# A change to a kernel

A Trainium2 kernel in raw Bass. Each change is traced through the code before it is run; then its result is given, and at the end why.

## The kernel

This version passes the check below. Lines that stand in the diff are not repeated here, as marked.

~~~python
from contextlib import ExitStack
import concourse.bass as bass
from concourse import mybir
ALU = mybir.AluOpType
ACT = mybir.ActivationFunctionType
AX = mybir.AxisListType
F32 = mybir.dt.float32
F32R = mybir.dt.float32r
BF16 = mybir.dt.bfloat16
P = 128
BANK = 512
# ... lines 12 to 23 stand in the diff
    x: bass.AP,
    cond: bass.AP,
    w_q: bass.AP,
    b_q: bass.AP,
    w_v: bass.AP,
    b_v: bass.AP,
    w_fc: bass.AP,
    w_proj: bass.AP,
    out: bass.AP,
):
    BATCHES, N, D = x.shape
    Q = cond.shape[1]
    H = w_fc.shape[0]
    GROUPS = BATCHES * N // BANK
    TT = BANK // P
    KD = D // P
    KQ = Q // P
# ... lines 41 to 47 stand in the diff
        return (w_proj[2 * a * P:2 * (a + 1) * P, c * BANK:(c + 1) * BANK].rearrange("(i p) h -> p i h", p=P),
# ... lines 49 to 64 stand in the diff
        def sb(name, shape, dt):
            return ctx.enter_context(nc.sbuf_tensor(name, shape, dt))
        def psum(name, shape, dt):
            return ctx.enter_context(nc.psum_tensor(name, shape, dt))
        def sem(name):
            return ctx.enter_context(nc.semaphore(name))
        sum_mat = sb("sum_mat", [P, P], F32)
        ident_b = sb("ident_b", [P, P], BF16)
        ident_f = sb("ident_f", [P, P], F32)
        ones = sb("ones", [P, 1], F32)
        cond_sb = sb("cond_sb", [BATCHES, Q], F32)
        cond_t = sb("cond_t", [P, KQ, BATCHES], F32)
        bq_t = sb("bq_t", [P, KD], F32)
        bv_t = sb("bv_t", [P, KD], F32)
# ... lines 79 to 118 stand in the diff
        cond_loaded = sem("cond_loaded")
        wq_loaded = sem("wq_loaded")
        bias_loaded = sem("bias_loaded")
        wv_loaded = [sem(f"wv_loaded{i}") for i in range(2)]
        x0_loaded = [sem(f"x0_loaded{t}") for t in range(TT)]
        x_loaded = sem("x_loaded")
        res_loaded = sem("res_loaded")
        raw_loaded = [sem(f"raw_loaded{i}") for i in range(RAW_RING)]
        condt_done = sem("condt_done")
        condt_ready = sem("condt_ready")
        q_done = sem("q_done")
        q_ready = sem("q_ready")
        xt_done = sem("xt_done")
        summed = sem("summed")
        x1_ready = sem("x1_ready")
        h0_done = sem("h0_done")
        h0_relued = sem("h0_relued")
        h0_hi_done = sem("h0_hi_done")
        h0_split = sem("h0_split")
        abs_ready = sem("abs_ready")
# ... lines 139 to 148 stand in the diff
        relued = sem("relued")
        y_ready = sem("y_ready")
        sq_ready = sem("sq_ready")
        sq_added = sem("sq_added")
        hi_done = sem("hi_done")
        split = sem("split")
        projected = sem("projected")
        tile_summed = sem("tile_summed")
        sq_summed = sem("sq_summed")
        mean_ready = sem("mean_ready")
# ... lines 159 to 185 stand in the diff
                wait(sp, sign_ready, i - RAW_RING + 1)
                sp.dma_start(raw[:, i % RAW_RING, :].rearrange("p (i w) -> p i w", i=2), PAIRS[i][0]
# ... lines 188 to 294 stand in the diff
                pe.wait_ge(sq_added, HJ * (g + 1))
# ... lines 296 to 330 stand in the diff
                last = pe.transpose(ps_acc[:, 0, k * BATCHES:(k + 1) * BATCHES], cond_sb[:, k * P:(k + 1) * P],
# ... lines 332 to 420 stand in the diff
                dve.tensor_tensor(rsq[:], rstd0[:], rstd0[:], ALU.mult).then_inc(newton, 1)
                dve.wait_ge(newton, 3 * g + 2)
                dve.scalar_tensor_tensor(out=half[:], in0=mean_sq[:], scalar=-0.5, in1=rsq[:], op0=ALU.mult,
                                         op1=ALU.mult).then_inc(newton, 1)
# ... lines 425 to 558 stand in the diff
            act.activation(root[:, 0:1], ones[:], ACT.Sqrt)
# ... lines 560 to 602 stand in the diff
            pool.memset(ones[:], 1.0).then_inc(cleared, 1)
            pool.wait_ge(cleared, 4)
            for b in range(P // N):
                pool.memset(sum_mat[b * N:(b + 1) * N, b * N:(b + 1) * N], 1.0).then_inc(cleared, 1)
            pool.wait_ge(cleared, 4 + P // N)
            pool.affine_select(out=sum_mat[:], in_=sum_mat[:], compare_op=ALU.not_equal, fill=float(N + 1), base=0,
                               pattern=[[-1, P]], channel_multiplier=1).then_inc(cleared, 1)
            pool.affine_select(out=ident_b[:], in_=ident_b[:], compare_op=ALU.not_equal, fill=1.0, base=0,
                               pattern=[[-1, P]], channel_multiplier=1).then_inc(cleared, 1)
            pool.affine_select(out=ident_f[:], in_=ident_f[:], compare_op=ALU.not_equal, fill=1.0, base=0,
# ... lines 613 to 627 stand in the diff
    import numpy as _np
    import concourse.bacc as _bacc
    from concourse import mybir as _mybir
    from concourse.bass_utils import run_bass_kernel_spmd as _run
    nc = _bacc.Bacc("TRN2", target_bir_lowering=False, num_devices=1)
    arrays, args = {}, []
    for name in _INS:
        a = _np.ascontiguousarray(inputs[name])
        arrays[f"in_{name}_dram"] = a
        args.append(nc.dram_tensor(f"in_{name}_dram", a.shape, _mybir.dt.from_np(a.dtype), kind="ExternalInput").ap())
    for i, (shape, dtype) in enumerate(_OUTS):
        dt = _mybir.dt.from_np(_np.dtype(dtype))
        args.append(nc.dram_tensor(f"out_{i}_dram", shape, dt, kind="ExternalOutput").ap())
    adaln_ffn(nc, *args)
    r = _run(nc, [arrays], core_ids=[0])
    return r.results[0]["out_0_dram"]
~~~

## The check

Each version is built for the chip and then run in the instruction-level simulator with its race detector on. The run must end, and the outputs must be finite and agree with the reference within bounds. A version can fail by a data race, a semaphore race, a deadlock, NaN or inf, wrong values, a read of memory that it has not written, or a refusal by the build. The simulator fills memory that was never written with NaN and refuses most reads of bytes that still belong to an earlier tile. The race detector takes semaphore waits and drains, with what follows from them, as order. Queue order serves between TensorE's matmuls and transposes, except in the row-tile case below; on another engine it does not order a compute instruction's write after an earlier compute instruction's read, whatever the distance. It also counts as data races, when nothing orders them, two engines on one PSUM bank and 32-partition quadrant, reads included; two matmuls from different row tiles of one tiling mode into one bank and quadrant; and two Pool instructions in which different Q7 cores both read or both write the same 16 partitions, the cores being counted from each operand's start partition. A wait on an engine's compute instruction covers its earlier compute instructions. Most reads of SBUF or PSUM bytes last written under another tensor's name are refused, padding included.

## Change 1, to the kernel above

~~~diff
--- before.py
+++ after.py
@@ -12,12 +12,15 @@
 TERN_GROUP = 64
 MIN_SCALE = 1e-8
 RMS_EPS = 2.0 ** -23
+RAW_RING = 2
+READ_RING = 3
 RING = 2
-SQ_RING = 4
-RAW_RING = 4
+ACC_RING = 3
+SQ_RING = 2
+AHEAD = 2
 WARM_UP = 12
 def wait(engine, semaphore, count):
-    if not isinstance(count, int) or count > 0:
+    if count > 0:
         engine.wait_ge(semaphore, count)
 def adaln_ffn(
     nc: bass.Bass,
@@ -41,7 +44,9 @@
     HJ = H // P
     GB = BANK // N
     SG = 2 * BANK // TERN_GROUP
-    assert D == BANK and GROUPS > 2 and TT == 4 and KD == 4
+    UNITS = GROUPS * KD
+    TILES = GROUPS * HJ
+    assert D == BANK and GROUPS == 4 and TT == 4 and KD == 4
     def fc_pair(a):
         return w_fc[2 * a * P:2 * (a + 1) * P, :].rearrange("(i p) d -> p i d", p=P), 2 * a
     def proj_pair(c, a):
@@ -49,16 +54,14 @@
                 HJ + KD * c + 2 * a)
     PAIRS = []
     for c in range(HJ // TT):
-        PAIRS += [fc_pair(2 * c), proj_pair(c, 0), proj_pair(c, 1), fc_pair(2 * c + 1)]
-    EARLY = 4
-    ON_PE = set(range(EARLY)) | {len(PAIRS) - 1}
-    X_AT, H0_AT = {1: 1, 2: 2, 3: 3}, {4: 0, 6: 1, 8: 2, 10: 3}
-    LATER_X_AT, LATER_H0_AT = {1: 0, 3: 1, 5: 2, 7: 3}, {9: 0, 10: 1, 12: 2, 13: 3}
-    FINISH_AT = {2: 0, 4: 1, 6: 2, 8: 3}
-    def beside(g):
-        return (X_AT, H0_AT) if isinstance(g, int) and g == 0 else (LATER_X_AT, LATER_H0_AT)
+        PAIRS += [fc_pair(2 * c), fc_pair(2 * c + 1), proj_pair(c, 0), proj_pair(c, 1)]
+    def ready_pairs(at):
+        return [first for _, first in PAIRS].index(at // 2 * 2) + 1
+    SUMS_AT = 2
+    STEP_AT_UNIT = {0: 0, 1: 1, 2: 2, 4: 3, 5: 4, 8: 5, 9: 6, 12: 7, 13: 8, 14: 9, 15: 10}
+    STEP_AT_TILE = {0: 11, 2: 12, 4: 13, 6: 14, 8: 15}
     def sums_by_vector(g):
-        return not isinstance(g, int) or g > 1
+        return g > 1
     x_rows = x.rearrange("b n d -> (b n) d").rearrange("(g t p) d -> g p t d", p=P, t=TT)
     out_rows = out.rearrange("b n d -> (b n) d").rearrange("(g t p) d -> g t p d", p=P, t=TT)
     with ExitStack() as ctx:
@@ -79,40 +82,39 @@
         q_t = sb("q_t", [P, KD, BATCHES], F32)
         wv_sb = sb("wv_sb", [P, KD, D], F32)
         x_sb = sb("x_sb", [P, TT, D], F32)
-        x_res = sb("x_res", [P, TT, D], F32)
-        x1_t = sb("x1_t", [P, KD, BANK], F32)
+        x1_t = sb("x1_t", [P, RING, KD, BANK], F32)
         h0_f = sb("h0_f", [P, RING, BANK], F32)
-        h0_hi = sb("h0_hi", [P, KD, RING * BANK], F32R)
-        h0_lo = sb("h0_lo", [P, KD, RING * BANK], F32R)
+        h0_hi = sb("h0_hi", [P, KD, GROUPS * BANK], F32R)
+        h0_lo = sb("h0_lo", [P, KD, GROUPS * BANK], F32R)
         w_t = sb("w_t", [P, 2 * HJ, BANK], F32R)
         raw = sb("raw", [P, RAW_RING, 2 * BANK], F32)
-        w_abs = sb("w_abs", [P, RING, 2 * BANK], BF16)
-        w_sign = sb("w_sign", [P, RING, 2 * BANK], BF16)
-        w_signed = sb("w_signed", [P, RING, 2 * BANK], BF16)
-        w_mask = sb("w_mask", [P, RING, 2 * BANK], BF16)
+        w_abs = sb("w_abs", [P, READ_RING, 2 * BANK], BF16)
+        w_sign = sb("w_sign", [P, READ_RING, 2 * BANK], BF16)
+        w_scale = sb("w_scale", [P, RING, 2 * BANK], BF16)
+        w_mask = sb("w_mask", [P, 2 * BANK], BF16)
         w_tern = sb("w_tern", [P, RING, 2 * BANK], BF16)
         w_turned = sb("w_turned", [P, 2 * TT, P], BF16)
         batch_sum = sb("batch_sum", [P, GB], F32)
         abs_sum = sb("abs_sum", [P, SG], F32)
         scale = sb("scale", [P, RING, SG], BF16)
-        relu_y = sb("relu_y", [P, RING, BANK], F32)
-        y = sb("y", [P, RING, BANK], F32)
-        y_sq = sb("y_sq", [P, SQ_RING, BANK], F32)
         y_hi = sb("y_hi", [P, RING, BANK], F32R)
         y_lo = sb("y_lo", [P, RING, BANK], F32R)
-        sq_acc = sb("sq_acc", [P, BANK], F32)
         mean_sq = sb("mean_sq", [P, TT], F32)
         root = sb("root", [P, TT], F32)
         rstd0 = sb("rstd0", [P, TT], F32)
         rsq = sb("rsq", [P, TT], F32)
         half = sb("half", [P, TT], F32)
         rstd = sb("rstd", [P, TT], F32)
-        o_sb = sb("o_sb", [P, TT, D], F32)
-        wq_sb = o_sb[:, 0:KQ, :]
+        wq_sb = x1_t[:, 1, 0:KQ, :]
+        x_res = x_sb
+        o_sb = x1_t[:, 0]
+        relu_y = x1_t[:, 1, 0:RING, :]
+        y = x1_t[:, 1, RING:2 * RING, :]
+        y_sq = wv_sb[:, 0:SQ_RING, :]
+        sq_acc = wv_sb[:, SQ_RING, :]
         ps_out = psum("ps_out", [P, TT, BANK], F32)
-        ps_acc = psum("ps_acc", [P, RING, BANK], F32)
+        ps_acc = psum("ps_acc", [P, ACC_RING, BANK], F32)
         ps_x = psum("ps_x", [P, BANK], F32)
-        ps_tr = psum("ps_tr", [P, 2 * BANK], BF16)
         ps_sq = ps_x[:, 0:TT]
         consts_ready = sem("consts_ready")
         cleared = sem("cleared")
@@ -139,10 +141,10 @@
         sign_ready = sem("sign_ready")
         sum_ready = sem("sum_ready")
         scale_ready = sem("scale_ready")
+        spread_ready = sem("spread_ready")
         masked = sem("masked")
-        signed = sem("signed")
+        picked = sem("picked")
         tern_ready = sem("tern_ready")
-        tr_done = sem("tr_done")
         turned = sem("turned")
         wt_ready = sem("wt_ready")
         hid_done = sem("hid_done")
@@ -159,27 +161,22 @@
         root_ready = sem("root_ready")
         newton = sem("newton")
         rstd_ready = sem("rstd_ready")
-        even_copied = sem("even_copied")
-        odd_copied = sem("odd_copied")
         finished = sem("finished")
         stored = sem("stored")
         block = ctx.enter_context(nc.Block())
-        def turned_at(i):
-            on_pe = sum(k in ON_PE for k in range(i + 1))
-            return (tr_done, on_pe) if i in ON_PE else (turned, 16 * (i + 1 - on_pe))
-        def rest_of_h0(engine, g, m):
-            cols = bass.ds(g % RING * BANK, BANK)
-            engine.wait_ge(h0_hi_done, KD * g + m + 1)
-            engine.tensor_tensor(h0_lo[:, m, cols], h0_f[:, m % RING, :], h0_hi[:, m, cols], ALU.subtract).then_inc(h0_split, 1)
-        def add_squares(engine, g, j):
-            u = HJ * g + j
-            engine.wait_ge(sq_ready, u + 1)
+        def projected_at(v):
+            g, j = v // HJ, v % HJ
+            return (tile_summed, TT * (g + 1)) if j == HJ - 1 else (projected, (HJ - 1) * g + j + 1)
+        def add_squares(engine, v):
+            g, j = v // HJ, v % HJ
+            engine.wait_ge(sq_ready, v + 1)
             if j == 1:
                 wait(engine, sq_summed, g)
-                engine.tensor_tensor(sq_acc[:], y_sq[:, 0, :], y_sq[:, 1, :], ALU.add).then_inc(sq_added, 2)
+                engine.tensor_tensor(sq_acc[:], y_sq[:, (v - 1) % SQ_RING, :], y_sq[:, v % SQ_RING, :], ALU.add
+                                     ).then_inc(sq_added, 2)
             else:
-                engine.wait_ge(sq_added, u)
-                engine.tensor_tensor(sq_acc[:], sq_acc[:], y_sq[:, j % SQ_RING, :], ALU.add).then_inc(sq_added, 1)
+                engine.wait_ge(sq_added, v)
+                engine.tensor_tensor(sq_acc[:], sq_acc[:], y_sq[:, v % SQ_RING, :], ALU.add).then_inc(sq_added, 1)
         @block.sync
         def _(sp):
             def load_pair(i):
@@ -188,107 +185,109 @@
                              ).then_inc(raw_loaded[i % RAW_RING], 16)
             def turn_pair(i):
                 sp.wait_ge(tern_ready, i + 1)
-                sp.wait_ge(wt_ready, i)
+                wait(sp, wt_ready, i)
                 sp.dma_start_transpose(out=w_turned[:], in_=w_tern[:, i % RING, :]).then_inc(turned, 16)
             def load_wv(i):
                 cols = slice(i * D // 2, (i + 1) * D // 2)
                 sp.dma_start(wv_sb[:, :, cols], w_v[:, cols].rearrange("(k p) d -> p k d", p=P)
                              ).then_inc(wv_loaded[i], 16)
-            def load_x(dst, g, done):
-                sp.dma_start(dst[:], x_rows[bass.ds(g, 1)].rearrange("g p t d -> p (g t) d")).then_inc(done, 16)
+            def load_x(g):
+                sp.wait_ge(xt_done, KD * g)
+                sp.dma_start(x_sb[:], x_rows[g]).then_inc(x_loaded, 16)
+            def load_res(g):
+                if g == 0:
+                    sp.wait_ge(xt_done, KD * GROUPS)
+                else:
+                    sp.wait_ge(finished, TT * g)
+                sp.dma_start(x_res[:], x_rows[g]).then_inc(res_loaded, 16)
             sp.dma_start(cond_sb[:], cond).then_inc(cond_loaded, 16)
             for t in range(TT):
                 if t == TT - 1:
-                    sp.dma_start(wq_sb, w_q.rearrange("(k p) d -> p k d", p=P)).then_inc(wq_loaded, 16)
+                    sp.dma_start(wq_sb[:], w_q.rearrange("(k p) d -> p k d", p=P)).then_inc(wq_loaded, 16)
                 sp.dma_start(x_sb[:, t, :], x_rows[0, :, t, :]).then_inc(x0_loaded[t], 16)
             load_wv(0)
             load_pair(0)
+            load_wv(1)
             load_pair(1)
-            load_wv(1)
-            for i in range(2, RAW_RING + 1):
-                load_pair(i)
-            sp.wait_ge(xt_done, KD)
-            load_x(x_sb, 1, x_loaded)
-            for i in range(RAW_RING + 1, EARLY + RAW_RING):
-                load_pair(i)
-            for i in range(EARLY, len(PAIRS)):
+            load_x(1)
+            for i in range(len(PAIRS)):
                 if i + RAW_RING < len(PAIRS):
                     load_pair(i + RAW_RING)
-                if i not in ON_PE:
-                    turn_pair(i)
-            def store(g):
+                turn_pair(i)
+                if i == 2:
+                    load_x(2)
+                if i == 4:
+                    load_x(3)
+                if i == 7:
+                    load_res(0)
+            for g in range(GROUPS):
                 for t in range(TT):
                     sp.wait_ge(finished, TT * g + t + 1)
-                    sp.dma_start(out_rows[bass.ds(g, 1), t].rearrange("g p d -> p (g d)"), o_sb[:, t, :]
-                                 ).then_inc(stored, 16)
-            load_x(x_res, 0, res_loaded)
-            sp.wait_ge(xt_done, KD * 2)
-            load_x(x_sb, 2, x_loaded)
-            with sp.Fori(1, GROUPS - 2) as g:
-                store(g - 1)
-                load_x(x_res, g, res_loaded)
-                sp.wait_ge(xt_done, KD * (g + 2))
-                load_x(x_sb, g + 2, x_loaded)
-            for g in range(GROUPS - 2, GROUPS):
-                store(g - 1)
-                load_x(x_res, g, res_loaded)
-            store(GROUPS - 1)
+                    sp.dma_start(out_rows[g, t], o_sb[:, t, :]).then_inc(stored, 16)
+                if g + 1 < GROUPS:
+                    load_res(g + 1)
             sp.wait_ge(stored, 16 * TT * GROUPS)
         @block.tensor
         def _(pe):
-            def sum_x_block(t, k, dst):
-                return pe.matmul(dst[:, t * P:(t + 1) * P], x_sb[:, t, k * P:(k + 1) * P], sum_mat[:], start=True, stop=True)
-            def transpose_x(g, k):
-                if k == 0:
-                    pe.wait_ge(x_loaded, 16 * g)
-                for t in range(TT):
-                    if sums_by_vector(g):
-                        last = pe.transpose(ps_x[:, t * P:(t + 1) * P], x_sb[:, t, k * P:(k + 1) * P], ident_f[:])
-                    else:
-                        last = sum_x_block(t, k, ps_x)
-                last.then_inc(xt_done, 1)
-            def make_h0(g, m, dst):
-                pe.wait_ge(wv_loaded[m // 2], 16)
+            def sum_x_block(t, k):
+                return pe.matmul(ps_out[:, k, t * P:(t + 1) * P], x_sb[:, t, k * P:(k + 1) * P], sum_mat[:],
+                                 start=True, stop=True)
+            def sum_x(g):
+                pe.wait_ge(x_loaded, 16 * g)
+                pe.wait_ge(x1_ready, KD * g)
+                for k in range(KD):
+                    for t in range(TT):
+                        if sums_by_vector(g):
+                            last = pe.transpose(ps_out[:, k, t * P:(t + 1) * P], x_sb[:, t, k * P:(k + 1) * P], ident_f[:])
+                        else:
+                            last = sum_x_block(t, k)
+                    last.then_inc(xt_done, 1)
+            def make_h0(u):
+                g, m = u // KD, u % KD
+                if g == 0:
+                    pe.wait_ge(wv_loaded[m // 2], 16)
+                wait(pe, h0_relued, u - ACC_RING + 1)
                 for k in range(KD):
                     if m == 0:
                         pe.wait_ge(x1_ready, KD * g + k + 1)
-                    last = pe.matmul(dst, wv_sb[:, k, m * P:(m + 1) * P], x1_t[:, k, :],
+                    last = pe.matmul(ps_acc[:, u % ACC_RING, :], wv_sb[:, k, m * P:(m + 1) * P], x1_t[:, g % RING, k, :],
                                      start=(k == 0), stop=(k == KD - 1))
                 last.then_inc(h0_done, 1)
-            def transpose_pair(i):
-                pe.wait_ge(tern_ready, i + 1)
-                wait(pe, wt_ready, i)
-                for b in range(2 * TT):
-                    last = pe.transpose(ps_tr[:, b * P:(b + 1) * P], w_tern[:, i % RING, b * P:(b + 1) * P], ident_b[:])
-                last.then_inc(tr_done, 1)
-            def hidden(g, j):
-                wait(pe, relued, HJ * g + j - RING + 1)
-                if isinstance(g, int) and g == 0 and j % 2 == 0:
-                    pe.wait_ge(wt_ready, [at for _, at in PAIRS].index(j) + 1)
+            def hidden(v):
+                g, j = v // HJ, v % HJ
+                if v < ACC_RING:
+                    pe.wait_ge(h0_relued, UNITS + v - ACC_RING + 1)
+                else:
+                    pe.wait_ge(relued, v - ACC_RING + 1)
+                if g == 0 and j % 2 == 0:
+                    pe.wait_ge(wt_ready, ready_pairs(j))
+                if j == 0:
+                    pe.wait_ge(h0_split, KD * (g + 1))
                 for k in range(KD):
-                    if j == 0:
-                        pe.wait_ge(h0_split, KD * g + k + 1)
                     for part in (h0_hi, h0_lo):
-                        last = pe.matmul(ps_acc[:, j % RING, :], w_t[:, j, k * P:(k + 1) * P],
-                                         part[:, k, bass.ds(g % RING * BANK, BANK)],
+                        last = pe.matmul(ps_acc[:, (UNITS + v) % ACC_RING, :], w_t[:, j, k * P:(k + 1) * P],
+                                         part[:, k, g * BANK:(g + 1) * BANK],
                                          start=(k == 0 and part is h0_hi), stop=(k == KD - 1 and part is h0_lo))
                 last.then_inc(hid_done, 1)
-            def project(g, j):
+            def project_tile(v, t):
+                g, j = v // HJ, v % HJ
                 c, i = j // TT, j % TT
-                if isinstance(g, int) and g == 0 and i == 0:
-                    pe.wait_ge(wt_ready, [at for _, at in PAIRS].index(HJ + KD * c + 2) + 1)
-                pe.wait_ge(split, HJ * g + j + 1)
                 w = w_t[:, HJ + KD * c:HJ + KD * (c + 1), i * P:(i + 1) * P]
+                if j == 0:
+                    wait(pe, finished, TT * (g - 1) + t + 1)
+                for part in (y_hi, y_lo):
+                    last = pe.matmul(ps_out[:, t, :], part[:, v % RING, t * P:(t + 1) * P], w,
+                                     start=(j == 0 and part is y_hi), stop=(j == HJ - 1 and part is y_lo))
+                if j == HJ - 1:
+                    last.then_inc(tile_summed, 1)
+                return last
+            def project(v):
+                g, j = v // HJ, v % HJ
+                if g == 0 and j % TT == 0:
+                    pe.wait_ge(wt_ready, ready_pairs(HJ + KD * (j // TT) + 2))
+                pe.wait_ge(split, v + 1)
                 for t in range(TT):
-                    if j == 0:
-                        wait(pe, [even_copied, odd_copied][t % 2], (g - 1) * (TT // 2) + t // 2 + 1)
-                    for part in (y_hi, y_lo):
-                        last = pe.matmul(ps_out[:, t, :], part[:, j % RING, t * P:(t + 1) * P], w,
-                                         start=(j == 0 and part is y_hi), stop=(j == HJ - 1 and part is y_lo))
-                    if j == HJ - 1:
-                        last.then_inc(tile_summed, 1)
-                    if isinstance(g, int) and g == GROUPS - 1 and (j, t) == (HJ - 2, TT // 2):
-                        sum_squares(g)
+                    last = project_tile(v, t)
                 if j < HJ - 1:
                     last.then_inc(projected, 1)
             def sum_squares(g):
@@ -296,35 +295,6 @@
                 for t in range(TT):
                     last = pe.matmul(ps_sq[:, t:t + 1], sq_acc[:, t * P:(t + 1) * P], ones[:], start=True, stop=True)
                 last.then_inc(sq_summed, 1)
-            def group(g, pairs, more):
-                x_at, h0_at = beside(g)
-                for j in range(HJ):
-                    if j + 1 < HJ and (more or j != HJ - 2):
-                        hidden(g, j + 1)
-                    if j == HJ - 3 and not more:
-                        hidden(g, HJ - 1)
-                    if j + 1 == HJ and more:
-                        hidden(g + 1, 0)
-                    if EARLY - 1 + j in pairs and EARLY - 1 + j in ON_PE:
-                        transpose_pair(EARLY - 1 + j)
-                    if j == 0 and not (isinstance(g, int) and g == 0):
-                        pe.wait_ge(h0_relued, KD * (g + 1))
-                        sum_squares(g - 1)
-                    if more and j in x_at:
-                        k = x_at[j]
-                        if k == 0:
-                            wait(pe, mean_ready, g)
-                        else:
-                            pe.wait_ge(x1_ready, KD * (g + 1) + k)
-                        transpose_x(g + 1, k)
-                    if more and j in h0_at:
-                        m = h0_at[j]
-                        if m == 0:
-                            pe.wait_ge(x1_ready, KD * (g + 2))
-                        else:
-                            pe.wait_ge(h0_relued, KD * (g + 1) + m)
-                        make_h0(g + 1, m, ps_x[:])
-                    project(g, j)
             pe.wait_ge(consts_ready, 1)
             pe.wait_ge(cond_loaded, 16)
             for k in range(KQ):
@@ -332,89 +302,91 @@
                                     ident_f[0:BATCHES, 0:BATCHES])
             last.then_inc(condt_done, 1)
             for i in range(WARM_UP):
-                pe.matmul(ps_x[:, 0:P], ident_b[:], ident_b[:], start=True, stop=True)
+                pe.matmul(ps_acc[:, 1, 0:P], ident_b[:], ident_b[:], start=True, stop=True)
             for t in range(TT):
                 if t == TT - 1:
                     pe.wait_ge(condt_ready, 1)
                     pe.wait_ge(wq_loaded, 16)
                     for m in range(KD):
                         for k in range(KQ):
-                            last = pe.matmul(ps_acc[:, 1, m * BATCHES:(m + 1) * BATCHES], wq_sb[:, k, m * P:(m + 1) * P],
+                            last = pe.matmul(ps_x[:, m * BATCHES:(m + 1) * BATCHES], wq_sb[:, k, m * P:(m + 1) * P],
                                              cond_t[:, k, :], start=(k == 0), stop=(k == KQ - 1))
                     last.then_inc(q_done, 1)
                 pe.wait_ge(x0_loaded[t], 16)
                 for k in range(KD):
-                    last = sum_x_block(t, k, ps_out[:, k, :])
+                    last = sum_x_block(t, k)
                     if t == TT - 1:
                         last.then_inc(xt_done, 1)
-            for m in range(KD):
-                wait(pe, h0_relued, m - RING + 1)
-                make_h0(0, m, ps_acc[:, m % RING, :])
-                if m > 1:
-                    transpose_pair(m - 2)
-            transpose_x(1, 0)
-            transpose_pair(EARLY - 2)
-            hidden(0, 0)
-            group(0, range(EARLY - 1, len(PAIRS)), True)
-            with pe.Fori(1, GROUPS - 1) as g:
-                group(g, [], True)
-            group(GROUPS - 1, [], False)
+            for u in range(UNITS):
+                if u % KD == SUMS_AT and u // KD + 1 < GROUPS:
+                    sum_x(u // KD + 1)
+                make_h0(u)
+            for v in range(AHEAD):
+                hidden(v)
+            for v in range(TILES):
+                if v + AHEAD < TILES:
+                    hidden(v + AHEAD)
+                if v % HJ == HJ - 1:
+                    sum_squares(v // HJ)
+                project(v)
         @block.vector
         def _(dve):
-            def scaled(a):
+            def grouped(a):
                 return a.rearrange("p (s w) -> p s w", w=TERN_GROUP)
-            def spread(a):
-                return a.rearrange("p (s o) -> p s o", o=1).to_broadcast([P, SG, TERN_GROUP])
-            def scale_pair(i):
-                r = i % RING
+            def sum_pair(i):
                 dve.wait_ge(abs_ready, i + 1)
-                dve.tensor_reduce(abs_sum[:], scaled(w_abs[:, r, :]), AX.X, ALU.add).then_inc(sum_ready, 1)
+                wait(dve, scale_ready, i)
+                dve.tensor_reduce(abs_sum[:], grouped(w_abs[:, i % READ_RING, :]), AX.X, ALU.add).then_inc(sum_ready, 1)
                 dve.wait_ge(sum_ready, i + 1)
-                wait(dve, signed, i - RING + 1)
-                dve.tensor_scalar(scale[:, r, :], abs_sum[:], 1.0 / TERN_GROUP, MIN_SCALE,
+                wait(dve, spread_ready, i - RING + 1)
+                dve.tensor_scalar(scale[:, i % RING, :], abs_sum[:], 0.5 / TERN_GROUP, MIN_SCALE,
                                   ALU.mult, ALU.max).then_inc(scale_ready, 1)
-                dve.wait_ge(scale_ready, i + 1)
-                dve.scalar_tensor_tensor(out=scaled(w_mask[:, r, :]), in0=scaled(w_abs[:, r, :]), scalar=2.0,
-                                         in1=spread(scale[:, r, :]), op0=ALU.mult, op1=ALU.is_gt).then_inc(masked, 1)
             def ternary_pair(i):
+                dve.wait_ge(spread_ready, i + 1)
+                wait(dve, tern_ready, i)
+                dve.tensor_tensor(w_mask[:], w_abs[:, i % READ_RING, :], w_scale[:, i % RING, :], ALU.is_gt).then_inc(masked, 1)
                 dve.wait_ge(masked, i + 1)
-                dve.wait_ge(signed, i + 1)
-                if i >= RING:
-                    dve.wait_ge(*turned_at(i - RING))
-                dve.tensor_tensor(w_tern[:, i % RING, :], w_mask[:, i % RING, :], w_signed[:, i % RING, :], ALU.mult).then_inc(tern_ready, 1)
-            def scale_x(g, k, src):
+                dve.wait_ge(sign_ready, i + 1)
+                dve.tensor_tensor(w_mask[:], w_mask[:], w_sign[:, i % READ_RING, :], ALU.mult).then_inc(picked, 1)
+                dve.wait_ge(picked, i + 1)
+                wait(dve, turned, 16 * (i - RING + 1))
+                dve.tensor_tensor(w_tern[:, i % RING, :], w_mask[:], w_scale[:, i % RING, :], ALU.mult).then_inc(tern_ready, 1)
+            def step(i):
+                if i + 1 < len(PAIRS):
+                    sum_pair(i + 1)
+                ternary_pair(i)
+            def scale_x(g, k):
                 dve.wait_ge(xt_done, KD * g + k + 1)
-                x1 = x1_t[:, k, :].rearrange("p (b n) -> p b n", n=N)
-                src = src.rearrange("p (b n) -> p b n", n=N)
+                wait(dve, h0_done, KD * (g - 1))
+                x1 = x1_t[:, g % RING, k, :].rearrange("p (b n) -> p b n", n=N)
+                src = ps_out[:, k, :].rearrange("p (b n) -> p b n", n=N)
                 if sums_by_vector(g):
+                    at = 2 * (KD * (g - 2) + k)
+                    wait(dve, summed, at)
                     dve.tensor_reduce(batch_sum[:], src, AX.X, ALU.add).then_inc(summed, 1)
-                    dve.wait_ge(summed, 2 * (KD * (g - 2) + k) + 1)
+                    dve.wait_ge(summed, at + 1)
                     dve.scalar_tensor_tensor(out=x1, in0=src, scalar=float(N),
                                              in1=batch_sum[:].rearrange("p (b o) -> p b o", o=1).to_broadcast([P, GB, N]),
                                              op0=ALU.mult, op1=ALU.add).then_inc(summed, 1)
-                    dve.wait_ge(summed, 2 * (KD * (g - 2) + k) + 2)
+                    dve.wait_ge(summed, at + 2)
                     src = x1
                 dve.tensor_tensor(x1, src,
-                                  q_t[:, k, bass.ds(g * GB, GB)].rearrange("p (b o) -> p b o", o=1).to_broadcast([P, GB, N]),
+                                  q_t[:, k, g * GB:(g + 1) * GB].rearrange("p (b o) -> p b o", o=1).to_broadcast([P, GB, N]),
                                   ALU.mult).then_inc(x1_ready, 1)
-            def round_h0(g, m):
-                cols = bass.ds(g % RING * BANK, BANK)
-                dve.wait_ge(h0_relued, KD * g + m + 1)
-                dve.tensor_copy(h0_hi[:, m, cols], h0_f[:, m % RING, :]).then_inc(h0_hi_done, 1)
-            def split_y(g, j):
-                u = HJ * g + j
-                dve.wait_ge(y_ready, u + 1)
-                if j == 1:
-                    wait(dve, tile_summed, TT * g)
-                else:
-                    wait(dve, projected, (HJ - 1) * g + max(j - RING + 1, 0))
-                dve.tensor_copy(y_hi[:, j % RING, :], y[:, j % RING, :]).then_inc(hi_done, 1)
-                dve.wait_ge(hi_done, u + 1)
-                dve.tensor_tensor(y_lo[:, j % RING, :], y[:, j % RING, :], y_hi[:, j % RING, :], ALU.subtract).then_inc(split, 1)
-            def mean_square(g):
+            def round_h0(u):
+                g, m = u // KD, u % KD
+                dve.wait_ge(h0_relued, u + 1)
+                dve.tensor_copy(h0_hi[:, m, g * BANK:(g + 1) * BANK], h0_f[:, u % RING, :]).then_inc(h0_hi_done, 1)
+            def split_y(v):
+                dve.wait_ge(y_ready, v + 1)
+                if v >= RING:
+                    dve.wait_ge(*projected_at(v - RING))
+                dve.tensor_copy(y_hi[:, v % RING, :], y[:, v % RING, :]).then_inc(hi_done, 1)
+                dve.wait_ge(hi_done, v + 1)
+                dve.tensor_tensor(y_lo[:, v % RING, :], y[:, v % RING, :], y_hi[:, v % RING, :], ALU.subtract).then_inc(split, 1)
+            def inverse_root(g):
                 dve.wait_ge(sq_summed, g + 1)
                 dve.tensor_scalar(mean_sq[:], ps_sq, 1.0 / H, RMS_EPS, ALU.mult, ALU.add).then_inc(mean_ready, 1)
-            def inverse_root(g):
                 dve.wait_ge(root_ready, g + 1)
                 dve.reciprocal(rstd0[:], root[:]).then_inc(newton, 1)
                 dve.wait_ge(newton, 3 * g + 1)
@@ -425,134 +397,85 @@
                 dve.wait_ge(newton, 3 * g + 3)
                 dve.scalar_tensor_tensor(out=rstd[:], in0=half[:], scalar=1.5, in1=rstd0[:], op0=ALU.add,
                                          op1=ALU.mult).then_inc(rstd_ready, 1)
-            def copy_even(g):
-                wait(dve, stored, 16 * TT * g)
-                for t in range(0, TT, 2):
-                    dve.wait_ge(tile_summed, TT * g + t + 1)
-                    dve.tensor_copy(o_sb[:, t, :], ps_out[:, t, :]).then_inc(even_copied, 1)
-            def finish(g, t, sums):
+            def finish(g):
                 dve.wait_ge(rstd_ready, g + 1)
                 dve.wait_ge(res_loaded, 16 * (g + 1))
-                dve.scalar_tensor_tensor(out=o_sb[:, t, :], in0=sums[:, t, :], scalar=rstd[:, t:t + 1],
-                                         in1=x_res[:, t, :], op0=ALU.mult, op1=ALU.add).then_inc(finished, 1)
-            def group(g, pairs, more):
-                x_at, h0_at = beside(g)
-                later = not (isinstance(g, int) and g == 0)
-                for j in range(HJ):
-                    if EARLY + 1 + j in pairs:
-                        scale_pair(EARLY + 1 + j)
-                    if more and j - 1 in h0_at:
-                        round_h0(g + 1, h0_at[j - 1])
-                    if more and j in x_at and not later:
-                        scale_x(g + 1, x_at[j], ps_x[:])
-                    if EARLY + j in pairs:
-                        ternary_pair(EARLY + j)
-                    if j == HJ - 2 and not more:
-                        add_squares(dve, g, HJ - 1)
-                    if j + 1 < HJ:
-                        split_y(g, j + 1)
-                    elif more:
-                        split_y(g + 1, 0)
-                    if later and j == 0:
-                        mean_square(g - 1)
-                    if later and j == 1:
-                        inverse_root(g - 1)
-                    if more and j in x_at and later:
-                        scale_x(g + 1, x_at[j], ps_x[:])
-                    if later and j in FINISH_AT:
-                        t = FINISH_AT[j]
-                        dve.wait_ge([even_copied, odd_copied][t % 2], (g - 1) * (TT // 2) + t // 2 + 1)
-                        finish(g - 1, t, o_sb)
-                if more:
-                    copy_even(g)
+                wait(dve, stored, 16 * TT * g)
+                for t in range(TT):
+                    dve.wait_ge(tile_summed, TT * g + t + 1)
+                    dve.scalar_tensor_tensor(out=o_sb[:, t, :], in0=ps_out[:, t, :], scalar=rstd[:, t:t + 1],
+                                             in1=x_res[:, t, :], op0=ALU.mult, op1=ALU.add).then_inc(finished, 1)
             dve.wait_ge(condt_done, 1)
             dve.tensor_copy(cond_t[:], ps_acc[:, 0, 0:KQ * BATCHES].rearrange("p (k b) -> p k b", k=KQ)).then_inc(condt_ready, 1)
             for k in range(KD):
                 dve.wait_ge(q_ready, k + 1)
-                scale_x(0, k, ps_out[:, k, :])
-            scale_pair(0)
-            for m in range(KD):
-                if m + 1 < EARLY:
-                    scale_pair(m + 1)
-                ternary_pair(m)
-                round_h0(0, m)
-            dve.wait_ge(h0_split, KD - 1)
-            rest_of_h0(dve, 0, KD - 1)
-            scale_pair(EARLY)
-            scale_x(1, 0, ps_x[:])
-            split_y(0, 0)
-            group(0, range(EARLY, len(PAIRS)), True)
-            with dve.Fori(1, GROUPS - 1) as g:
-                group(g, [], True)
-            group(GROUPS - 1, [], False)
-            mean_square(GROUPS - 1)
+                scale_x(0, k)
+            sum_pair(0)
+            for u in range(UNITS):
+                g, m = u // KD, u % KD
+                if u > 0:
+                    round_h0(u - 1)
+                if g + 1 < GROUPS and m >= SUMS_AT:
+                    for k in range(2 * (m - SUMS_AT), 2 * (m - SUMS_AT) + 2):
+                        scale_x(g + 1, k)
+                if u in STEP_AT_UNIT:
+                    step(STEP_AT_UNIT[u])
+            round_h0(UNITS - 1)
+            for v in range(TILES):
+                split_y(v)
+                if v in STEP_AT_TILE:
+                    step(STEP_AT_TILE[v])
+                if v == TILES - 1:
+                    add_squares(dve, v)
+                if v % HJ == AHEAD - 1 and v >= HJ:
+                    inverse_root(v // HJ - 1)
+                    finish(v // HJ - 1)
             inverse_root(GROUPS - 1)
-            dve.wait_ge(stored, 16 * TT * (GROUPS - 1))
-            for t in range(TT):
-                dve.wait_ge(tile_summed, TT * (GROUPS - 1) + t + 1)
-                finish(GROUPS - 1, t, ps_out)
+            finish(GROUPS - 1)
         @block.scalar
         def _(act):
             def read_pair(i):
-                r = i % RING
                 act.wait_ge(raw_loaded[i % RAW_RING], 16 * (i // RAW_RING + 1))
-                wait(act, masked, i - RING + 1)
-                act.activation(w_abs[:, r, :], raw[:, i % RAW_RING, :], ACT.Abs).then_inc(abs_ready, 1)
-                wait(act, signed, i - RING + 1)
-                act.activation(w_sign[:, r, :], raw[:, i % RAW_RING, :], ACT.Sign).then_inc(sign_ready, 1)
+                wait(act, masked, i - READ_RING + 1)
+                act.activation(w_abs[:, i % READ_RING, :], raw[:, i % RAW_RING, :], ACT.Abs, scale=2.0).then_inc(abs_ready, 1)
+                wait(act, picked, i - READ_RING + 1)
+                act.activation(w_sign[:, i % READ_RING, :], raw[:, i % RAW_RING, :], ACT.Sign).then_inc(sign_ready, 1)
+            def spread_pair(i):
+                act.wait_ge(scale_ready, i + 1)
+                wait(act, tern_ready, i - RING + 1)
+                act.activation(w_scale[:, i % RING, :].rearrange("p (s w) -> p s w", w=TERN_GROUP),
+                               scale[:, i % RING, :].rearrange("p (s o) -> p s o", o=1).to_broadcast([P, SG, TERN_GROUP]),
+                               ACT.Copy).then_inc(spread_ready, 1)
             def keep_pair(i):
-                src = ps_tr[:] if i in ON_PE else w_turned[:].rearrange("p b w -> p (b w)")
                 at = PAIRS[i][1]
-                act.wait_ge(*turned_at(i))
-                act.activation(w_t[:, at:at + 2, :].rearrange("p i w -> p (i w)"), src, ACT.Copy).then_inc(wt_ready, 1)
-            def relu_h0(g, m, src):
-                act.wait_ge(h0_done, KD * g + m + 1)
-                wait(act, h0_split, KD * g + m - RING + 1)
-                act.activation(h0_f[:, m % RING, :], src, ACT.Relu, bias=bv_t[:, m:m + 1]).then_inc(h0_relued, 1)
-            def relu_hidden(g, j):
-                act.wait_ge(hid_done, HJ * g + j + 1)
-                act.activation(relu_y[:, j % RING, :], ps_acc[:, j % RING, :], ACT.Relu).then_inc(relued, 1)
-            def square_relu(g, j):
-                u = HJ * g + j
-                act.wait_ge(relued, u + 1)
-                wait(act, split, u - RING + 1)
-                act.activation(y[:, j % RING, :], relu_y[:, j % RING, :], ACT.Square).then_inc(y_ready, 1)
-            def square_y(g, j):
-                u = HJ * g + j
-                act.wait_ge(y_ready, u + 1)
-                wait(act, sq_added, u - SQ_RING + 1)
-                act.activation(y_sq[:, j % SQ_RING, :], y[:, j % RING, :], ACT.Square).then_inc(sq_ready, 1)
+                act.wait_ge(turned, 16 * (i + 1))
+                act.activation(w_t[:, at:at + 2, :].rearrange("p i w -> p (i w)"),
+                               w_turned[:].rearrange("p b w -> p (b w)"), ACT.Copy).then_inc(wt_ready, 1)
+            def step(i):
+                if i + 1 < len(PAIRS):
+                    spread_pair(i + 1)
+                if i + 2 < len(PAIRS):
+                    read_pair(i + 2)
+                if i > 0:
+                    keep_pair(i - 1)
+            def relu_h0(u):
+                m = u % KD
+                act.wait_ge(h0_done, u + 1)
+                wait(act, h0_split, u - RING + 1)
+                act.activation(h0_f[:, u % RING, :], ps_acc[:, u % ACC_RING, :], ACT.Relu, bias=bv_t[:, m:m + 1]
+                               ).then_inc(h0_relued, 1)
+            def hidden_tile(v):
+                act.wait_ge(hid_done, v + 1)
+                act.activation(relu_y[:, v % RING, :], ps_acc[:, (UNITS + v) % ACC_RING, :], ACT.Relu).then_inc(relued, 1)
+                act.wait_ge(relued, v + 1)
+                wait(act, split, v - RING + 1)
+                act.activation(y[:, v % RING, :], relu_y[:, v % RING, :], ACT.Square).then_inc(y_ready, 1)
+                act.wait_ge(y_ready, v + 1)
+                wait(act, sq_added, v - SQ_RING + 1)
+                act.activation(y_sq[:, v % SQ_RING, :], y[:, v % RING, :], ACT.Square).then_inc(sq_ready, 1)
             def take_root(g):
                 act.wait_ge(mean_ready, g + 1)
                 act.activation(root[:], mean_sq[:], ACT.Sqrt).then_inc(root_ready, 1)
-            def copy_odd(g):
-                wait(act, stored, 16 * TT * g)
-                for t in range(1, TT, 2):
-                    act.wait_ge(tile_summed, TT * g + t + 1)
-                    act.activation(o_sb[:, t, :], ps_out[:, t, :], ACT.Copy).then_inc(odd_copied, 1)
-            def group(g, pairs, more):
-                x_at, h0_at = beside(g)
-                for j in range(HJ):
-                    tile = (g, j + 1) if j + 1 < HJ else (g + 1, 0)
-                    last = j + 1 == HJ and not more
-                    if not last:
-                        relu_hidden(*tile)
-                    if EARLY - 1 + j in pairs and EARLY - 1 + j in ON_PE:
-                        keep_pair(EARLY - 1 + j)
-                    if not last:
-                        square_relu(*tile)
-                    if j == 1 and not (isinstance(g, int) and g == 0):
-                        take_root(g - 1)
-                    if not last:
-                        square_y(*tile)
-                    if EARLY - 1 + j in pairs and EARLY - 1 + j not in ON_PE:
-                        keep_pair(EARLY - 1 + j)
-                    if EARLY + 2 + j in pairs:
-                        read_pair(EARLY + 2 + j)
-                    if more and j in h0_at:
-                        relu_h0(g + 1, h0_at[j], ps_x[:])
-                if more:
-                    copy_odd(g)
             act.dma_start(bq_t[:], b_q.rearrange("(m p) -> p m", p=P), allow_slow_non_contiguous=True).then_inc(bias_loaded, 16)
             act.dma_start(bv_t[:], b_v.rearrange("(m p) -> p m", p=P), allow_slow_non_contiguous=True).then_inc(bias_loaded, 16)
             act.wait_ge(consts_ready, 1)
@@ -560,43 +483,33 @@
             act.wait_ge(bias_loaded, 32)
             act.wait_ge(q_done, 1)
             for m in range(KD):
-                act.activation(q_t[:, m, :], ps_acc[:, 1, m * BATCHES:(m + 1) * BATCHES], ACT.Relu,
+                act.activation(q_t[:, m, :], ps_x[:, m * BATCHES:(m + 1) * BATCHES], ACT.Relu,
                                bias=bq_t[:, m:m + 1]).then_inc(q_ready, 1)
             read_pair(0)
-            for m in range(KD):
-                read_pair(m + 1)
-                relu_h0(0, m, ps_acc[:, m % RING, :])
-                if m > 1:
-                    keep_pair(m - 2)
-            read_pair(EARLY + 1)
-            keep_pair(EARLY - 2)
-            relu_hidden(0, 0)
-            square_relu(0, 0)
-            square_y(0, 0)
-            group(0, range(EARLY - 1, len(PAIRS)), True)
-            with act.Fori(1, GROUPS - 1) as g:
-                group(g, [], True)
-            group(GROUPS - 1, [], False)
+            read_pair(1)
+            spread_pair(0)
+            for u in range(UNITS):
+                if u > 0:
+                    relu_h0(u - 1)
+                if u in STEP_AT_UNIT:
+                    step(STEP_AT_UNIT[u])
+            relu_h0(UNITS - 1)
+            for v in range(TILES):
+                hidden_tile(v)
+                if v in STEP_AT_TILE:
+                    step(STEP_AT_TILE[v])
+                if v - 2 in STEP_AT_TILE and STEP_AT_TILE[v - 2] == len(PAIRS) - 1:
+                    keep_pair(len(PAIRS) - 1)
+                if v % HJ == AHEAD - 1 and v >= HJ:
+                    take_root(v // HJ - 1)
             take_root(GROUPS - 1)
         @block.gpsimd
         def _(pool):
-            def sign_pair(i):
-                pool.wait_ge(sign_ready, i + 1)
-                pool.wait_ge(scale_ready, i + 1)
-                wait(pool, tern_ready, i - RING + 1)
-                pool.tensor_tensor(w_signed[:, i % RING, :].rearrange("p (s w) -> p s w", w=TERN_GROUP),
-                                   w_sign[:, i % RING, :].rearrange("p (s w) -> p s w", w=TERN_GROUP),
-                                   scale[:, i % RING, :].rearrange("p (s o) -> p s o", o=1).to_broadcast([P, SG, TERN_GROUP]),
-                                   ALU.mult).then_inc(signed, 1)
-            def group(g, pairs, more):
-                x_at, h0_at = beside(g)
-                for j in range(HJ):
-                    if EARLY + 1 + j in pairs:
-                        sign_pair(EARLY + 1 + j)
-                    if j > 0 and (more or j < HJ - 1):
-                        add_squares(pool, g, j)
-                    if more and j - 1 in h0_at:
-                        rest_of_h0(pool, g + 1, h0_at[j - 1])
+            def rest_of_h0(u):
+                g, m = u // KD, u % KD
+                cols = slice(g * BANK, (g + 1) * BANK)
+                pool.wait_ge(h0_hi_done, u + 1)
+                pool.tensor_tensor(h0_lo[:, m, cols], h0_f[:, u % RING, :], h0_hi[:, m, cols], ALU.subtract).then_inc(h0_split, 1)
             pool.memset(sum_mat[:], 0.0).then_inc(cleared, 1)
             pool.memset(ident_b[:], 0.0).then_inc(cleared, 1)
             pool.memset(ident_f[:], 0.0).then_inc(cleared, 1)
@@ -613,15 +526,11 @@
                                pattern=[[-1, P]], channel_multiplier=1).then_inc(cleared, 1)
             pool.wait_ge(cleared, 7 + P // N)
             pool.nop().then_inc(consts_ready, 1)
-            sign_pair(0)
-            for m in range(KD - 1):
-                sign_pair(m + 1)
-                rest_of_h0(pool, 0, m)
-            sign_pair(EARLY)
-            group(0, range(EARLY, len(PAIRS)), True)
-            with pool.Fori(1, GROUPS - 1) as g:
-                group(g, [], True)
-            group(GROUPS - 1, [], False)
+            for u in range(UNITS):
+                rest_of_h0(u)
+            for v in range(TILES - 1):
+                if v % HJ > 0:
+                    add_squares(pool, v)
 _INS = ['x', 'cond_1024', 'L0_cond_W3', 'L0_cond_b3', 'L0_cond_W2', 'L0_cond_b2', 'L0_ffn_W_fc', 'L0_ffn_W_proj']
 _OUTS = [((32, 64, 512), 'float32')]
 def kernel(**inputs):
~~~

### Trace

1. Hunks in order.
- Constants: RAW_RING 2, READ_RING 3, ACC_RING 3, SQ_RING 2, AHEAD 2.
- PAIRS reordered; step tables. With x (32,64,512): GROUPS 4, KD 4, UNITS 16. The tables end at step 15, so 16 pairs, HJ 16, TILES 64; `cond_1024` gives KQ 8.
- SBUF: h0_hi/h0_lo hold all groups; wq_sb, o_sb, relu_y, y alias x1_t; x_res is x_sb; y_sq, sq_acc alias wv_sb. PSUM: ps_acc 3 banks, ps_tr gone.
- Semaphores: spread_ready, picked added; signed, tr_done, even/odd_copied removed.
- SP: all pairs turned by DMA transpose; new load order.
- PE: all h0 units first, then hidden/project; q moves to ps_x.
- DVE: sum_pair, ternary_pair, finish straight from ps_out.
- ACT: spread_pair, hidden_tile, new step.
- Pool: rest_of_h0 and add_squares only.

2. Is the new wq_sb legal? `wq_sb = x1_t[:, 1, 0:KQ, :]` slices a dimension of size KD = 4. The old line `o_sb[:, 0:KQ, :]` sliced TT = 4 and passed, which conflicts with KQ = 8 from step 1. The name is not a shape: the passing code forces KQ <= 4, so step 1 is corrected and the slice fits.

3. SBUF bytes per partition. h0_hi + h0_lo: 65536. w_t: 32×2048 = 65536. x1_t 16384; wv_sb, x_sb 8192 each; h0_f 4096; raw 8192; w_abs, w_sign 6144 each; w_scale 4096; w_mask 2048; w_tern 4096; w_turned 2048; y_hi, y_lo 4096 each. Running sum: 131072, 147456, 163840, 167936, 176128, 188416, 192512, 194560, 198656, 200704, 208896. Small: sum_mat 512, ident_b 256, ident_f 512, ones 4, cond_sb at most 2048, cond_t 512, q_t 512, biases 32, batch_sum 32, abs_sum 64, scale 64, six stats 96: 4644. Total 213540 against about 208 KiB = 212992, the usable size in the Trainium skill's page SBUF — State Buffer. That is 548 over at Q = 512. At Q = 256 cond_sb and cond_t shrink by 1280, giving 212260, under by 732. Q is not printed and the limit is approximate, so space stays open. PSUM: 4+3+1 = 8 banks.

4. Pair pipeline for deadlock. SP order: load2, turn0, load3, turn1, load4, turn2, load_x(2), load5, turn3, load6, turn4, load_x(3) ... load9, turn7, load_res(0), load10, turn8.
- load_x(1) waits xt_done 4, given early. PE sum_x(1) at u=2 waits x1_ready 4, met.
- load_x(2) follows turn2 (tern_ready 3, DVE step 2 at u=2; wt_ready 2, ACT step 2 at u=2, keep_pair(1)). ACT u=2 needs relu_h0(1), read_pair(4) needs load4, issued before turn2. Clear. PE needs x(2) at u=6.
- load_x(3) follows turn4: DVE step 4 at u=5, ACT keep(3) at u=5; xt_done 12 comes at PE u=6, which needs x1_ready 8 (DVE u=3). Clear.
- DVE step 5 at u=8 has sum_pair(6), needing read_pair(6) in ACT step 4 (u=5), load6 before turn4. ACT step 5 at u=8 reads pair 7; load7 follows load_x(3), needing only PE u=6. Clear.
- load_res(0) waits xt_done 16 (PE u=10), after turn7: DVE u=12, wt_ready 7 at ACT u=12. Already past.
- ACT step i: spread(i+1) waits scale_ready i+2 (DVE step i, first part) and tern_ready i. DVE ternary(i) needs spread i from ACT step i-1, turned 16(i-1). read_pair(i+2) waits masked i, picked i. No cycle.

5. Tile phase. wt_ready after ACT step i is i; after u=15 it is 10. hidden j=2: ready_pairs(2) = 2; j=4: 5; j=8: 9; j=10: 10; j=12: 13; j=14: 14. wt 11 at v=0, 12 at v=2, 13 at v=4, 14 at v=6, 15 at v=8, 16 at v=10. project j=8 needs ready_pairs(26) = 12; j=12 needs ready_pairs(30) = 16, given at ACT v=10, whose hidden(10) was issued at PE v=8. Met.
Group end: PE at v=15 issues hidden(17), sum_squares(0) (sq_added 16), project(15). DVE finish(0) sits at v=17 after split_y(17), which waits `projected_at(15)` = tile_summed 4, met. project(16) waits finished 1..4. ACT take_root(0) follows hidden_tile(17): needs split 16 and sq_added 16, met; mean_ready follows split_y(17). Pool add_squares(17) waits sq_summed 1. hidden_tile(18): sq_added 17 needs Pool v=17's +2, from 16 to 18; needs sq_ready 18, met. The last: DVE adds v=63. No deadlock.

6. Aliases.
- scale_x(1,k) overwrites wq_sb after xt_done 5, a PE increment behind the q matmuls; ordered.
- relu_y and y overwrite x1_t[:,1], read by make_h0(12..15); hid_done follows on PE. Ordered.
- y_sq overwrites wv_sb, read by PE make_h0; covered through hid_done. sq_acc likewise via sq_ready.
- o_sb = x1_t[:,0]: finish waits tile_summed, and stored for reuse.
- x_res: load_res(0) after xt_done 16; later after finished 4g.
- ps_sq in ps_x: q reads long covered. sum_squares(g+1) against DVE's read of ps_sq(g): project(16g+16) waited finished, which follows mean_ready via newton. Closed.

7. ps_out. sum_x(g) waits x1_ready 4g, the last DVE reader. project(0) start: split 1 is later on DVE than scale_x(3,3), and covers it. finish reads bank t while PE writes bank t+1; separate banks.

8. ps_acc. make_h0(0) writes bank 0 after x1_ready 1, later on DVE than the cond_t copy. make_h0(u) waits h0_relued u-2. hidden(0) uses bank 16%3 = 1, last read by relu_h0(13): waits 14. hidden(2) bank 0, unit 15: waits 16. Later relued v-2. Closed.

9. Same-engine write after read.
- ACT relu_y slot v%2: read by the Square of v-2; ACT waited y_ready v-1 in that tile. y slot: read by DVE (split v-1) and by y_sq Square of v-2 on ACT. ACT waits `relued v+1` before the write, an ACT increment later than that Square, and the check counts it as covering earlier ones. Closed.
- h0_f: h0_split u-1 covers Pool, and DVE's copy through h0_hi_done.
- DVE abs_sum: `wait(dve, scale_ready, i)`. w_mask: tern_ready i. batch_sum: summed `at`; for g=2,k=0 no earlier use.
- scale_x final in-place multiply waits at+2. scale_x g=2 waits h0_done 4, g=3 waits 8: slot readers done.
- w_abs reuse: masked follows the reduce. w_scale: tern_ready i-1. w_turned: wt_ready i.
- mean_sq(g+1) against ACT root read and DVE half: newton waits cover. root rewrite: mean_ready g+1 follows the reciprocal. rstd rewrite against finish(g) reads: DVE waits newton 3g+3, later.
- turned: one transpose in flight, since turn i waits keep i-1. raw_loaded per slot. x_loaded, res_loaded serial. stored is waited only at full group counts, 64g, all issued before finish(g).

10. Values. w_abs = 2|w|; sum × 0.5/64 = mean|w|; mask 2|w| > scale, times sign, times scale: the old product. The sum of bf16 doubled values is exact scaling. Pairs 0-3 and 15 now go through the DMA transpose that the other pairs used, same destination layout.

11. Weighing. No deadlock, race or value fault was found. The one open item is SBUF, within a few hundred bytes of the limit, depending on Q and padding; a build refusal would come first. The riskiest access is y's overwrite on ACT, closed by `act.wait_ge(relued, v + 1)`. The rings look trimmed to fit; a pass is slightly more likely than a refusal.

Verdict before the run: it passes the check (chance of passing: 55 in 100).

### Result

The version passed the check. It also gave the right result on a Trainium2 chip.

## Why change 1 passed

A near version failed with a data race:

~~~text
RaceCondition: Single-core race (core 0)
WRITE(abs_sum) without proper synchronization with prior op READ(abs_sum) which is DVE instruction #7, but this WRITE is only synchronized with DVE instructions through #6.
Prior Instruction I-1602 : DVE TensorScalarPtr wait:S[sum_ready]>=1 out=[dt.bfloat16@scale_set:[[32, 128], [1, 16]]] in=[dt.float32@abs_sum_set:[[16, 128], [1, 16]], 0.0078125, 0.00000001] op0=AluOpType.mult reverse0=False op1=AluOpType.max reverse1=False apply_transpose=False is_tensor_scalar_addr=False is_scalar_tensor_tensor=False is_tensor_tensor_scan=False negate_second_output=False  update:S[scale_ready]++1
[cut]
~~~

From that version to this one:

~~~diff
--- before.py
+++ after.py
@@ -336,4 +336,5 @@
             def sum_pair(i):
                 dve.wait_ge(abs_ready, i + 1)
+                wait(dve, scale_ready, i)
                 dve.tensor_reduce(abs_sum[:], grouped(w_abs[:, i % READ_RING, :]), AX.X, ALU.add).then_inc(sum_ready, 1)
                 dve.wait_ge(sum_ready, i + 1)
@@ -343,4 +344,5 @@
             def ternary_pair(i):
                 dve.wait_ge(spread_ready, i + 1)
+                wait(dve, tern_ready, i)
                 dve.tensor_tensor(w_mask[:], w_abs[:, i % READ_RING, :], w_scale[:, i % RING, :], ALU.is_gt).then_inc(masked, 1)
                 dve.wait_ge(masked, i + 1)
@@ -361,4 +363,5 @@
                 if sums_by_vector(g):
                     at = 2 * (KD * (g - 2) + k)
+                    wait(dve, summed, at)
                     dve.tensor_reduce(batch_sum[:], src, AX.X, ALU.add).then_inc(summed, 1)
                     dve.wait_ge(summed, at + 1)
~~~

`abs_sum` is a single buffer. In `sum_pair`, the `tensor_reduce` writes it and the `tensor_scalar` into `scale` reads it. The rule comes from the check and its message: on VectorE, queue order does not order a write after an earlier read.

The near version's message shows the gap. VectorE runs the `cond_t` copy (#1), four `scale_x(0, k)` (#2 to #5), the reduce of `sum_pair(0)` (#6) and its `tensor_scalar` (#7, I-1602, scalar 0.5/64 = 0.0078125). At u = 0, `step(0)` calls `sum_pair(1)` at once, and its reduce is the write: the message is cut before naming it, but no other write of `abs_sum` after #7 is ordered only through #6. Its order reached only #6, through `sum_ready` >= 1, and `abs_ready` 2 does not depend on #7. `wait(dve, scale_ready, 1)` waits on #7's own increment and closes the gap.

From pair 2 on, `dve.wait_ge(masked, i + 1)` in the intervening `ternary_pair` already covers the read, so pair 1 is the exposed trip. The old `scale_pair` was protected by `dve.wait_ge(scale_ready, i + 1)`, which this change removed.

The Trainium skill's page VectorE: DVE Perf Modes measures stale reads after a write on one engine and does not say whether this write after a read does harm. The near version on a chip: not run.

The trace in hindsight. The forecast was right. Step 9 decided it by closing `abs_sum` with `wait(dve, scale_ready, i)`, though step 11 named y's overwrite as riskiest.

False: step 1, "`cond_1024` gives KQ 8", a guess from a name, withdrawn in step 2 for KQ <= 4; Q is not printed. False: step 9, "DVE waits newton 3g+3, later". That count is reached before `finish(g)`; the rewrite of `rstd` in `inverse_root(g + 1)` waits 3g+6, which closes it.

Step 3's totals, 213540 and 212260, recount correctly but rested on the unprinted Q. The build settles that SBUF fits, without showing Q or the exact limit.

To carry over. When a change removes a same-engine wait or puts two calls of a helper back to back on VectorE, check each single-slot scratch buffer: its rewrite needs a wait on the earlier reader's increment or a later one, or an explicit drain. Trace the first trip separately, since other waits may cover only the later trips.
